# A change to a kernel

A Trainium2 kernel in raw Bass. Each change is traced through the code before it is run; then its result is given, and at the end why.

## The inputs

From the reference program:

~~~python
kernel_name = 'mk_gnn_resnorm_d2_gnn_r8_f70c3b'
~~~

The reference program's inputs, by name, type and shape:

~~~text
x: float32 [1250, 512]
src: int32 [21250]
dst: int32 [21250]
node_vec1: float32 [1250, 1]
L0_gnn_W1: float32 [512, 1024]
L0_gnn_b1: float32 [1024]
L0_gnn_W2: float32 [1024, 512]
L0_gnn_b2: float32 [512]
L0_gnn_eps: float32 [1]
L1_gnn_f_w1: float32 [64, 16]
L1_gnn_f_b1: float32 [16]
L1_gnn_f_w2: float32 [16, 16]
L1_gnn_f_b2: float32 [16]
L1_gnn_s1_w: float32 [4, 16, 512]
L1_gnn_s1_b: float32 [4, 512]
L1_gnn_b1_w: float32 [4, 16, 512]
L1_gnn_b1_b: float32 [4, 512]
L1_gnn_wq: float32 [4, 512, 512]
L1_gnn_bq: float32 [4, 512]
L1_gnn_wk: float32 [4, 512, 512]
L1_gnn_bk: float32 [4, 512]
L1_gnn_wv: float32 [4, 512, 512]
L1_gnn_bv: float32 [4, 512]
L1_gnn_wo: float32 [4, 512, 512]
L1_gnn_bo: float32 [4, 512]
L1_gnn_s2_w: float32 [4, 16, 512]
L1_gnn_s2_b: float32 [4, 512]
L1_gnn_b2_w: float32 [4, 16, 512]
L1_gnn_b2_b: float32 [4, 512]
L1_gnn_m_w1: float32 [4, 512, 512]
L1_gnn_m_b1: float32 [4, 512]
L1_gnn_m_w2: float32 [4, 512, 512]
L1_gnn_m_b2: float32 [4, 512]
~~~

## The kernel

This version passes the check below. Parts that the changes do not touch are left out, as marked.

~~~python
from contextlib import ExitStack
import numpy as np
import concourse.bass as bass
from concourse import mybir
ALU = mybir.AluOpType
ACT = mybir.ActivationFunctionType
AX = mybir.AxisListType
F32 = mybir.dt.float32
F32R = mybir.dt.float32r
BF16 = mybir.dt.bfloat16
F16 = mybir.dt.float16
I32 = mybir.dt.int32
P = 128
N = 1250
D = 512
E = 21250
H1 = 1024
L = 4
H = 4
KD = D // P
NT = -(-N // P)
NP = NT * P
ET = 125
NE = E // ET
# ... lines 25 to 28 left out
EPS = 1e-5
BANK = 512
ROUND = 12582912.0
TWO_PI = (6.28125, 0.0019353071693331003, 1.0253131677018246e-11)
# ... lines 33 to 44 stand in the diff
    n = jobs.index(job) + 1
    return jobs[:n] + [step] + jobs[n:]
def l0_jobs():
# ... lines 48 to 58 stand in the diff
    for i in range(NT + 1):
        mine = [(product, i, 0)] if i < NT else []
        if product != "Y":
            jobs += mine
        elif i >= 1:
            jobs.append(("N0", i - 1, 0))
# ... lines 65 to 77 left out
    jobs = after(turned_and_dense("WO", "M1", "M1"), ("WO", 0, 0), ("AV", 0, 0))
    jobs = [("OS", t, 0) for t in range(2)] + jobs
# ... lines 80 to 83 left out
    jobs = turned_and_dense(product, "Q", "Q")
    jobs = after(jobs, ("Q", 1, 1), ("W", "K", 0))
    jobs += [("K", m, g) for g in range(3) for m in range(KD)]
    jobs = after(jobs, ("K", KD - 1, 1), ("W", "V", 0))
    jobs += [("V", t, 0) for t in range(NT)]
    jobs = after(jobs, ("V", NT - 3, 0), ("S0", 0, 0))
    for gh in range(2):
        jobs = after(jobs, ("V", 2 + gh, 0), ("QP", gh, 0))
# ... lines 92 to 94 left out
class Counts:
    def __init__(self, jobs, before=None):
        self.jobs, self.products, self.before = jobs, [], before
        first = before.next_bank if before else 0
        self.made, self.act_out, self.dve_out, self.bank = {}, {}, {}, {}
        made, act, dve = before.end if before else (0, 0, 0)
        for kind, a, b in jobs:
# ... lines 102 to 122 left out
        self.made, self.act, self.dve, self.block = made, act, dve, block
def gnn_kernel(nc, x_in, src, dst, noise, W1, b1, W2, b2, eps0, f_w1, f_b1, f_w2, f_b2, s1_w, s1_b,
               b1_w, b1_b, wq, bq, wk, bk, wv, bv, wo, bo, s2_w, s2_b, b2_w, b2_b, m_w1, m_b1,
               m_w2, m_b2, out):
    l0 = Counts(l0_jobs())
# ... lines 128 to 134 left out
    U = len(UNITS)
# ... lines 136 to 159 left out
    x_first = nc.dram_tensor("x_first", (NT * P, D), F32, kind="Internal").ap()
    mask_dram = nc.dram_tensor("mask_dram", (NT, P, NP), F32, kind="Internal").ap()
    with ExitStack() as ctx:
        def sb(name, shape, dt=F32):
            return ctx.enter_context(nc.sbuf_tensor(name, shape, dt))
        def sem(name):
# ... lines 166 to 172 stand in the diff
        ve = sb("ve", [P, NT])
        half = sb("half", [P, 1])
        minus_one = sb("minus_one", [P, 1])
        small = sb("small", [P, 2, 4])
        rec_rows = sb("rec_rows", [P, 4, 32])
        eps1 = sb("eps1", [P, 1])
# ... lines 179 to 185 stand in the diff
        sb("slab", [P, sum(n for _, n in SLAB) // 4 + 8])
        offset = {}
        for name, size in SLAB:
            offset[name] = base
            base += size
        def at(part, plus, name, shape, dt=F32):
            return nc.alloc_sbuf_tensor_at(name, shape, dt, offset=offset[part] + plus)
        x = at("x", 0, "x", [P, NT, D])
        cond = at("cond", 0, "cond", [96, N], F32R)
# ... lines 195 to 197 left out
        v_low = at("x", 5120, "v_low", [P, NT, D], F32R)
# ... lines 199 to 203 left out
        q_parts = at("q_parts", 0, "q_parts", [P, 2, 2, 2 * P], F32R)
# ... lines 205 to 221 left out
        def turned_places(gh, half):
            first = HALVES[half][0]
            return slice(first + half * (gh % 2) * (NT // 2), first + half * (gh % 2) * (NT // 2) + NT // 2)
        y = at("y", 0, "y", [P, 3, D])
        film = at("film", 0, "film", [96, 2 * D], F32R)
        film_raw = at("film_raw", 0, "film_raw_t", [96, 2 * D])
# ... lines 228 to 234 stand in the diff
        mask_out = at("yp", 20480, "mask_out", [P, 2, NP])
# ... lines 236 to 242 stand in the diff
        idx_rows = at("yp", 14848, "idx_rows", [P, 4, ET], I32)
        idx_f = at("yp", 16896, "idx_f", [P, 4, ET])
        span = at("yp", 18944, "span", [P, 4, NT])
        tl = at("yp", 19200, "tl", [NT, 2, NE])
        tl_iota = at("yp", 20608, "tl_iota", [NT, NE])
        tl_i32 = at("yp", 21504, "tl_i32", [NT, NE], I32)
        parts = at("yp", 24896, "parts", [1, 3, NT])
        most = at("yp", 25024, "most", [1, 1])
        spans = at("yp", 24832, "spans", [P, 4])
        bounds = at("yp", 24576, "bounds", [NT, 4])
        edge_of = at("yp", 24640, "edge_of", [NT, 2])
# ... lines 254 to 264 stand in the diff
        w1_in, w2_in, b2_in = sem("w1_in"), sem("w2_in"), sem("b2_in")
        consts = sem("consts")
        idx_t, tiles_s = sem("idx_transposed"), sem("edge_tables")
        bounds_ready, bounds_turned = sem("bounds_ready"), sem("bounds_turned")
        dv = sem("dve_step")
        hot_ready, hot_used = sem("hot_ready"), sem("hot_used")
        gap_ready, dst_hot_ready, minus_dst_ready = sem("dst_gap_ready"), sem("dst_hot_ready"), sem("minus_dst_ready")
        counts_out = sem("counts_out")
        cond_dve, cond_act = sem("cond_dve"), sem("cond_act")
        made = sem("product_made")
# ... lines 275 to 281 stand in the diff
        padded, tails_clear = sem("padding_cleared"), sem("tails_clear")
        w_in = [sem("w_in_first"), sem("w_in_second")]
        w_high, w_ready = sem("w_high"), sem("w_ready")
        bqk_in, mb1_in, film_in = sem("bq_bk_in"), sem("m_b1_in"), sem("film_in")
        bv_in, bo_in, mb2_in = sem("bv_in"), sem("bo_in"), sem("m_b2_in")
        film_hi, film_ready = sem("film_high"), sem("film_ready")
        q_high, q_ready = sem("q_high"), sem("q_ready")
        o_high, o_ready = sem("o_high"), sem("o_ready")
        h_high, h_ready = sem("h_high"), sem("h_ready")
        scored, masked, negm_s, exp_done = sem("scored"), sem("masked"), sem("neg_max"), sem("exp_done")
        den_s, rec_ready, rec_turned, scaled = sem("denominator"), sem("reciprocal"), sem("reciprocal_turned"), sem("head_scaled")
        rec_clear = sem("reciprocals_cleared")
        rec_saved = [sem(f"reciprocal_saved_{n}") for n in range(2)]
        rep_in = [sem(f"reciprocal_spread_{n}") for n in range(4)]
        v_high, v_ready = sem("v_high"), sem("v_ready")
        x_spilled, x_back = sem("x_spilled"), [sem(f"x_back_{t}") for t in range(NT)]
        turned, p_high, p_ready, summed, head_out = sem("turned"), sem("weights_high"), sem("weights_ready"), sem("summed"), sem("head_out")
# ... lines 299 to 304 stand in the diff
        TILES_DONE = 13
        def all_edge_tiles(engine):
            found = []
            for j in range(0, NT, 4):
# ... lines 309 to 313 left out
        def edge_tiles(eng, packed):
            first = eng.snap(packed & (QUADS_AT - 1)).with_bounds(min_val=0, max_val=NE - 1)
            quads = eng.snap((packed >> 8) & (BEFORE_AT // QUADS_AT - 1)).with_bounds(min_val=1, max_val=NE // HOT + 1)
            before = eng.snap(packed >> 14).with_bounds(min_val=0, max_val=NT * (NE // HOT + 1))
            return first, quads, before
        @block.sync
        def _(sp):
            for a, ind in enumerate((src, dst)):
# ... lines 322 to 335 stand in the diff
                sp.dma_start(col_bias[:, n, :], b[i].rearrange("(m p) -> p m", p=P),
                             allow_slow_non_contiguous=True).then_inc(s_, 16)
            def load_row(n, b, i, s_):
                sp.dma_start(row_bias[:, n, :], b[bass.ds(i, 1)].broadcast_to([P, D])).then_inc(s_, 16)
            def load_film(i, sw, sb_, bw, bb):
                for c, (wt, bt) in enumerate(((sw, sb_), (bw, bb))):
                    for r in range(3):
                        sp.dma_start(film_raw[32 * r:32 * r + 16, c * D:(c + 1) * D], wt[i]).then_inc(film_in, 16)
                        sp.dma_start(film_raw[32 * r + 16:32 * r + 17, c * D:(c + 1) * D], bt[bass.ds(i, 1)]).then_inc(film_in, 16)
            def load_w(kind, wt, i):
                p = w_place(kind)
                sp.dma_start(w_raw[:, p, 1, :, :], wt[i].rearrange("(k p) n -> p k n", p=P)).then_inc(w_in[p], 16)
            load_col(0, bq, 0, bqk_in)
            load_col(1, bk, 0, bqk_in)
# ... lines 350 to 364 stand in the diff
            sp.wait_ge(l0_twice, 2 * NT)
            load_row(2, m_b2, 0, mb2_in)
            for t in range(NT):
                sp.wait_ge(l0_ready, t + 1)
# ... lines 369 to 460 left out
        def _(pool):
            nc.gpsimd.memset(ident[:], 0.0).then_inc(consts, 1)
            nc.gpsimd.memset(half[:], -0.5).then_inc(consts, 1)
            nc.gpsimd.memset(edge[:, 0, :], -1.0).then_inc(consts, 1)
            nc.gpsimd.memset(edge[:, 1, :], -1.0).then_inc(consts, 1)
            pool.wait_ge(consts, 4)
            nc.gpsimd.affine_select(out=ident_r[:], in_=ident[:], compare_op=ALU.not_equal, fill=1.0, base=0,
                                    pattern=[[-1, P]], channel_multiplier=1).then_inc(consts, 1)
            nc.gpsimd.iota(iota_n[:], [[1, NP]], base=0, channel_multiplier=0,
                           allow_small_or_imprecise_dtypes=True).then_inc(consts, 1)
            nc.gpsimd.iota(tl_i32[:], [[1, NE]], base=0, channel_multiplier=0).then_inc(consts, 1)
            nc.gpsimd.iota(edge_of_i[:], [[P, 2]], base=0, channel_multiplier=P).then_inc(consts, 1)
            nc.gpsimd.memset(earlier[:], 1.0).then_inc(consts, 1)
            pool.wait_ge(consts, CONSTS - 3)
# ... lines 475 to 481 stand in the diff
                pool.sem_inc(passed)
                nc.gpsimd.tensor_scalar(ve[0:R, t:t + 1], mv[0:R, t, 1:2], EPS, None, ALU.add).then_inc(ve_s, 1)
                pool.wait_ge(ve_s, n + 1)
                nc.gpsimd.tensor_tensor(rstd[0:R, t:t + 1], ve[0:R, t:t + 1], half[0:R, :], ALU.pow).then_inc(rstd_ready, 1)
            def split_film(n):
# ... lines 487 to 490 left out
                nc.gpsimd.tensor_tensor(film[64:96, :], film_raw[64:96, :], film[64:96, :].bitcast(F32),
                                        ALU.subtract).then_inc(film_ready, 1)
                pool.wait_ge(film_ready, n + 1)
            nc.gpsimd.memset(film_raw[:], 0.0).then_inc(padded, 1)
# ... lines 495 to 517 stand in the diff
                pool.wait_ge(dve_out, c.dve + jl.dve_out["FS", t, 0])
                nc.gpsimd.tensor_tensor(x[0:R, t, :], x[0:R, t, :], row_bias[0:R, row, :], ALU.add).then_inc(biased, 1)
            pool.wait_ge(x1_saved, 16 * NT)
            pool.wait_ge(bo_in, 16)
# ... lines 522 to 529 left out
            def reciprocal(u, i):
                gh, k = u // 2, u % 2
                R = rows(2 * (gh // H) + k)
                pool.wait_ge(exp_done, i * U + u + 1)
                pool.sem_inc(passed)
                nc.gpsimd.tensor_scalar(small[0:R, k, 3:4], small[0:R, k, 2:3], 0.5, None, ALU.max).then_inc(den_s, 1)
                pool.wait_ge(den_s, i * U + u + 1)
                nc.gpsimd.tensor_tensor(rec[0:R, gh % 2, k:k + 1], small[0:R, k, 3:4], minus_one[0:R, :],
                                        ALU.pow).then_inc(rec_ready, 1)
# ... lines 539 to 608 left out
        def _(act):
# ... lines 610 to 619 left out
            def dst_hots(j, t, quad):
# ... lines 621 to 625 left out
                nc.scalar.activation(hot[0:ET, HOT - 2:HOT, NP:NP + P], dst_gap[:], ACT.Relu, bias=1.0,
                                     scale=-1.0).then_inc(dst_hot_ready, 1)
# ... lines 628 to 630 left out
            def counts_copy(j, tiles_before):
# ... lines 632 to 634 left out
                nc.scalar.copy(counts[:, :, bass.ds(at_column, P)],
                               ps_flat[:, BANK * 3 * (j % 2):BANK * 3 * (j % 2) + NP].rearrange("p (i d) -> p i d", d=P)
                               ).then_inc(counts_out, 1)
            for j, packed in enumerate(all_edge_tiles(mybir.EngineType.Activation)):
                first, quads, before = edge_tiles(act, packed)
                dst_hots(j, first, before)
                if j:
                    counts_copy(j - 1, before)
# ... lines 643 to 663 stand in the diff
                                     bias=l0_bias[:, a:a + 1]).then_inc(act_out, 1)
            p_reg = act.alloc_register("p_reg")
            act.reg_mov(p_reg, 0)
            p_place = act.snap(p_reg).with_bounds(min_val=0, max_val=8)
            def q_part(gh, i, queries_out=None):
                g, h = gh // H, gh % H
                wd = rows(2 * g) + rows(2 * g + 1)
                if gh < 2:
                    act.wait_ge(dve_out, queries_out)
# ... lines 673 to 675 left out
            def split_head_outputs(t, i):
                R = rows(t)
                act.wait_ge(scaled, i * GH + (t // 2 + 1) * H)
                nc.scalar.copy(kh[:, 0, :, t * P:t * P + R], q[:, :, t * P:t * P + R]).then_inc(o_high, 1)
            def exp(u, i):
# ... lines 681 to 684 left out
                    act.wait_ge(rec_ready, i * U + u - 1)
                act.sem_inc(passed)
                to = s_first[:] if u == 0 else s[0:R, bass.ds(p_place + (u % 2) * NP, NP)]
                nc.scalar.activation(to, masked_of(u), ACT.Exp, bias=small[0:R, u % 2, 1:2],
# ... lines 689 to 694 stand in the diff
                    if kind == "S0":
                        exp(0, c.block + 1)
                    if kind == "QP":
                        q_part(a, c.block + 1, c.dve + jl.dve_out["Q", KD - 1, 2])
                    elif kind == "W":
# ... lines 700 to 702 left out
                        nc.scalar.copy(w[:, p, 0, :, :], w_raw[:, p, 1, :, :]).then_inc(w_high, 1)
# ... lines 704 to 706 left out
                    elif kind in ON_SCALAR:
                        act.wait_ge(made, c.made + jl.made[kind, a, b])
                        bank = ps[:, jl.bank[kind, a, b], :]
# ... lines 710 to 713 left out
                        elif kind == "K":
                            c0, cn = GROUPS[b]
# ... lines 716 to 719 left out
                        else:
                            c0, cn = GROUPS[b]
# ... lines 722 to 759 left out
        def _(dve):
            step = [0]
            def chain(ins):
                step[0] += 1
                ins.then_inc(dv, 1)
                dve.wait_ge(dv, step[0])
# ... lines 766 to 798 left out
            chain(nc.vector.tensor_tensor(beyond, beyond, first_tile, ALU.subtract))
            chain(nc.vector.tensor_scalar(beyond, beyond, 0.25, 0.375, ALU.mult, ALU.add))
            nc.vector.tensor_scalar(beyond, beyond, ROUND, ROUND, ALU.add, ALU.subtract).then_inc(bounds_ready, 1)
            dve.wait_ge(bounds_turned, 1)
            chain(nc.vector.tensor_copy(parts[:], ps[0:1, 7, 0:3 * NT].rearrange("p (a j) -> p a j", j=NT)))
            chain(nc.vector.scalar_tensor_tensor(parts[:, 0, :], parts[:, 1, :], float(QUADS_AT), parts[:, 0, :], ALU.mult, ALU.add))
# ... lines 805 to 811 stand in the diff
            def hots(j, t, n):
                for m in range(HOT):
                    dve.wait_ge(hot_used, n + m + 1)
                    src_hot = nc.vector.tensor_scalar(hot[0:ET, m, 0:NP], iota_n[0:ET],
# ... lines 816 to 821 left out
            for j, packed in enumerate(all_edge_tiles(mybir.EngineType.DVE)):
                first, quads, before = edge_tiles(dve, packed)
# ... lines 824 to 841 left out
            def mask_tile(t):
                if t == 0:
                    dve.wait_ge(counts_out, NT + 2)
                if t >= 2:
                    dve.wait_ge(mask_saved[t % 2], 16 * (t // 2))
                nc.vector.tensor_scalar(mask_log[:, t % 2, :], counts[:, t, :], 1.0, None, ALU.max).then_inc(mask_dve, 1)
                nc.vector.tensor_scalar(mask_out[:, t % 2, :], counts[:, t, :], 0.5, NOTHING, ALU.is_lt,
                                        ALU.mult).then_inc(mask_dve, 1)
                dve.wait_ge(mask_dve, 2 * t + 2)
                dve.wait_ge(mask_ln, t + 1)
                nc.vector.tensor_tensor(mask_out[:, t % 2, :], mask_out[:, t % 2, :], mask_log[:, t % 2, :],
# ... lines 853 to 895 stand in the diff
                if kind == "NB":
                    if (a, b) == (0, 0):
                        dve.wait_ge(act_out, l0.act_out["XT", NT - 1, 0])
# ... lines 899 to 913 stand in the diff
                dve.wait_ge(v_high, i * NT + t + 1)
                R = rows(t)
                nc.vector.tensor_tensor(v_low[0:R, t, :], v_sum[0:R, t, :], v[0:R, t, :].bitcast(F32),
                                        ALU.subtract).then_inc(v_ready, 1)
# ... lines 918 to 1094 left out
        def _(pe):
# ... lines 1096 to 1124 left out
            for a, (value, onto) in enumerate(((0, ident), (1, ident), (1, earlier))):
                mine = mm(ps[0:1, 7, a * NT:(a + 1) * NT], bounds[:, value:value + 1], onto[0:NT, 0:NT], start=True, stop=True)
# ... lines 1127 to 1133 left out
            def count_block(j, place, quads, before):
                pe.wait_ge(counts_out, j + 1)
                def quad(q, first):
                    n = q * HOT
                    for m in range(HOT):
# ... lines 1139 to 1141 left out
                        for i in range(NT):
                            c0 = place * 3 * BANK + i * P
                            mine = mm(ps_flat[:, c0:c0 + P], hot[0:ET, m, i * P:(i + 1) * P], hot[0:ET, m, NP:NP + P],
# ... lines 1145 to 1155 left out
            def neighbour_sums(left, right):
                for kind, a, b in l0.jobs:
                    if kind == "NB":
                        c0, cn = GROUPS[b]
                        bank = bank_of(l0, (kind, a, b), zero_now)
                        for n in range(2):
                            for k in range(NT):
                                R = rows(k)
                                if n == 1 and (a, b) == (0, 0):
                                    pe.wait_ge(x_split, k + 1)
                                mine = mm(bank[:, 0:cn], left[n](R, k)[:, a * P:(a + 1) * P], right(counts[0:R, k, c0:c0 + cn]),
                                          start=(n == 0 and k == 0), stop=(n == 1 and k == NT - 1))
                        mine.then_inc(made, 1)
            most_quads = pe.value_load(table[0:1, NT:NT + 1], min_val=1, max_val=NE // HOT + 1)
            with pe.If(most_quads <= EXACT // (HOT * ET)):
                neighbour_sums((lambda R, k: x_high[0:R, k, :], lambda R, k: x_low[0:R, k, :]), lambda part: part.bitcast(F32R))
# ... lines 1172 to 1204 stand in the diff
                gh = u // 2
                if k == 0:
                    pe.wait_ge(q_ready, i * GH + gh + 1)
                if u >= 1:
                    pe.wait_ge(masked, i * U + u)
                for b, (c0, cn) in enumerate(((0, 512), (512, 512), (1024, 256))):
                    mine = three_passes(ps[0:R, b, 0:cn], lambda n: q_parts[:, gh % 2, n, k * P:k * P + R],
                                        lambda n: kh[:, n, h, c0:c0 + cn])
                mine.then_inc(scored, 1)
            def weigh(gh, part, i):
# ... lines 1215 to 1224 left out
                for n, (a, b) in enumerate(((1, 0), (0, 0), (0, 1))):
                    if b == 1:
                        pe.wait_ge(p_ready, weights)
                    for t in HALVES[part]:
                        left = (v, v_low)[a][:, t, h * P:(h + 1) * P]
                        mine = mm(sums(gh, wd), left, pT[:, b, place + t, 0:wd], start=(n == 0 and t == 0),
# ... lines 1231 to 1233 left out
            def products(jl, c, norm):
                for kind, a, b in jl.jobs:
# ... lines 1236 to 1246 left out
                    bank = bank_of(jl, (kind, a, b), c)
                    if kind in ("FS", "FB"):
                        R = rows(a)
                        if a == 0 and kind == "FS":
                            pe.wait_ge(film_ready, norm + 1)
                            if jl is qkv0:
                                pe.wait_ge(cond_dve, 7)
                        c0 = 0 if kind == "FS" else D
                        mine = mm(bank[0:R, :], cond[:, a * P:a * P + R], film[:, c0:c0 + D], start=True, stop=True)
# ... lines 1256 to 1266 stand in the diff
                        for k in range(KD):
                            mine = nc.tensor.transpose(bank[:, k * P:k * P + R], y[0:R, a % 3, k * P:(k + 1) * P],
                                                       ident[0:R, 0:R])
                    elif kind in ("Q", "K", "M1"):
                        c0, cn = GROUPS[b]
# ... lines 1272 to 1274 left out
                        if a == 0 and kind != "K":
                            pe.wait_ge(dve_out, c.dve + jl.dve_out["T", TILES_OF[b][-1], 0])
                        for k in range(KD):
                            mine = three_passes(bank[:, 0:cn], lambda n: w[:, p, n, k, a * P:(a + 1) * P],
                                                lambda n: yT[:, n, k, c0:c0 + cn], k == 0, k == KD - 1)
                    else:
                        R = rows(a)
                        p = w_place(kind)
                        left = yT if kind == "V" else kh
# ... lines 1284 to 1289 left out
                        for k in range(KD):
                            mine = three_passes(bank[0:R, :], lambda n: left[:, n, k, a * P:a * P + R],
                                                lambda n: w[:, p, n, k, :], k == 0, k == KD - 1)
                    mine.then_inc(made, 1)
            def attention(c):
                i = c.block
                pe.wait_ge(dve_out, c.dve)
                for u, (g, h, k) in enumerate(UNITS):
# ... lines 1298 to 1303 left out
                    for half, tiles in enumerate(HALVES):
# ... lines 1305 to 1307 left out
                        for t in tiles:
                            if u:
                                mine = nc.tensor.transpose(turn[:, t - tiles[0], :].bitcast(F32R),
                                                           s_of(u)[:, t * P:(t + 1) * P].bitcast(F32R), ident_r[0:R, 0:R])
                            else:
                                mine = nc.tensor.transpose(turn[:, t - tiles[0], :], s_of(u)[:, t * P:(t + 1) * P], ident[0:R, 0:R])
# ... lines 1314 to 1343 left out
~~~

## The check

Each version is built for the chip and then run in the instruction-level simulator with its race detector on. The run must end, and the outputs must be finite and agree with the reference within bounds. A version can fail by a data race, a semaphore race, a deadlock, NaN or inf, wrong values, a read of memory that it has not written, or a refusal by the build. The simulator fills memory that was never written with NaN and refuses most reads of bytes that still belong to an earlier tile.

## Change 1, to the kernel above

~~~diff
--- before.py
+++ after.py
@@ -33,12 +33,14 @@
 GROUPS = [(0, 512), (512, 512), (1024, N - 1024)]
 TILES_OF = [range(0, 4), range(4, 8), range(8, NT)]
 NG = NT // 2
+QUARTERS = 4
+QUARTER = NP // QUARTERS
 UNITS = [(g, h, s) for g in range(NG) for h in range(H) for s in range(2)]
 def rows(t):
     return min(P, N - t * P)
 ON_SCALAR = ("XT", "H", "M1", "T", "K")
 ON_VECTOR = ("NB", "C1", "C2", "Y", "WO", "FS", "FB", "T", "M2", "Q", "K", "V")
-STEPS = ("W", "OS", "QP", "N0", "SIN", "EXP", "AV", "S0")
+STEPS = ("W", "OS", "QP", "N0", "SIN", "EXP", "AV", "S0", "W2", "HS")
 MASK_PLACE = (0, 1, 2, 3, 0, 2, 3, 0, 2, 3)
 HALVES = (range(0, NT // 2), range(NT // 2, NT))
 def after(jobs, job, step):
@@ -48,11 +50,16 @@
     jobs = [("XT", t, 0) for t in range(NT)]
     jobs += [("NB", m, g) for g in range(3) for m in range(KD)]
     jobs += [("H", m, g) for g in range(3) for m in range(H1 // P)]
-    for job, step in ((("H", 0, 2), "C2"), (("H", 1, 1), "C1")):
-        for g in (2, 1, 0):
-            jobs = after(jobs, job, (step, g, 0))
-    jobs = after(jobs, ("H", 7, 0), ("SIN", 0, 0))
-    jobs = after(jobs, ("H", 3, 1), ("EXP", 0, 0))
+    for n in range(QUARTERS - 1, -1, -1):
+        jobs = after(jobs, ("H", 1, 1), ("C2", n, 0))
+    for n in (1, 0):
+        jobs = after(jobs, ("H", 6, 0), ("C1", n, 0))
+    jobs = after(jobs, ("H", 4, 0), ("SIN", 0, 0))
+    jobs = after(jobs, ("H", 7, 0), ("EXP", 0, 0))
+    jobs = after(jobs, ("H", 2, 1), ("W2", 0, 0))
+    jobs = after(jobs, ("H", 7, 1), ("W2", 1, 0))
+    jobs = after(jobs, ("H", 3, 2), ("HS", 0, 0))
+    jobs = after(jobs, ("H", 7, 2), ("HS", 1, 0))
     return jobs
 def turned_and_dense(product, dense, weights):
     jobs = []
@@ -166,7 +173,7 @@
             return ctx.enter_context(nc.semaphore(name))
         ident_r = sb("ident", [P, P], F32R)
         ident = ident_r[:].bitcast(F32)
-        freq = sb("freq", [32, 2])
+        freq = sb("freq", [P, 2])
         stat6 = sb("stat6", [P, NT, 6])
         mv = sb("mv", [P, NT, 2])
         rstd = sb("rstd", [P, NT])
@@ -179,7 +186,7 @@
         table = sb("table", [1, NT + 1], I32)
         col_bias = sb("col_bias", [P, 3, KD])
         l0_bias = sb("l0_bias", [P, H1 // P])
-        f_bias = sb("f_bias", [16, 2])
+        f_bias = sb("f_bias", [QUARTERS * 16, 2])
         SLAB = [("x", 20480), ("v_low", 5120), ("cond", 5024), ("q", 20480), ("kh", 40960), ("v", 20480), ("yp", 40960), ("q_parts", 4096),
                 ("w", 32768), ("y", 6144), ("film", 4096), ("film_raw", 4096), ("row_bias", 6144)]
         base = -(-nc.sbuf_base // 32) * 32
@@ -228,7 +235,6 @@
         row_bias = at("row_bias", 0, "row_bias_t", [P, 3, D])
         relu_out = at("v", 0, "relu_out", [P, 2, D])
         counts = at("kh", 0, "counts", [P, NT, NP])
-        phase = at("yp", 20480, "phase", [64, 2, N])
         xT = at("q", 0, "xT", [P, KD, N])
         x_high = at("w", 0, "x_high", [P, NT, D], F32R)
         x_low = at("x", 0, "x_low", [P, NT, D], F32R)
@@ -236,7 +242,15 @@
         mask_log = at("yp", 30720, "mask_log", [P, 2, NP])
         hidden = at("kh", 0, "hidden", [P, H1 // P, N])
         w1_l0 = at("w", 20480, "w1_l0", [P, KD, H1])
+        w1_low = at("w", 20480, "w1_low", [P, KD, H1], F32R)
+        w1_high = at("yp", 0, "w1_high", [P, KD, H1], F32R)
+        rst_low = at("q", 0, "rst_low", [P, KD, N], F32R)
+        rst_high = [at(part, plus, f"rst_high_{n}", [P, KD, GROUPS[n][1]], F32R)
+                    for n, (part, plus) in enumerate((("v_low", 0), ("yp", 30720), ("yp", 16384)))]
         w2_l0 = at("w", 0, "w2_l0", [P, H1 // P, D])
+        w2_low = at("w", 0, "w2_low", [P, H1 // P, D], F32R)
+        w2_high = at("q", 0, "w2_high", [P, KD, N], F32R)
+        hid = at("v", 0, "hid", [P, 2, 2, H1 // P, P], F32R)
         x1 = at("v", 0, "x1", [P, NT, D])
         iota_n = at("yp", 0, "iota_n", [P, NP], F16)
         hot = at("yp", 2560, "hot", [P, HOT, NP + P], BF16)
@@ -254,11 +268,13 @@
         edge_of_i = at("yp", 24672, "edge_of_i", [NT, 2], I32)
         earlier = at("yp", 24704, "earlier", [NT, NT])
         rel = at("v", 0, "rel", [NT, 3, NE])
-        emb = at("v", 0, "emb", [64, KD, N])
+        emb = at("v", 13312, "emb", [P, 5, QUARTER])
+        cond_raw = at("yp", 20480, "cond_raw", [32, N])
         edge = at("film", 0, "edge", [ET, 2, NEP])
         minus_dst = at("v", 10240, "minus_dst", [ET, NEP])
         dst_gap = at("v", 12288, "dst_gap", [ET, 2, P])
-        f_mats = at("q_parts", 0, "f_mats", [64, 32])
+        f_first = at("q_parts", 0, "f_first", [P, 2, QUARTERS * 16])
+        f_second = at("q_parts", 512, "f_second", [QUARTERS * 16, QUARTERS, 16])
         ps = ctx.enter_context(nc.psum_tensor("ps", [P, 8, BANK], F32))
         ps_flat = ps[:].rearrange("p b c -> p (b c)")
         idx_in, x_in_s, small_in, noise_in = sem("idx_in"), sem("x_loaded"), sem("small_in"), sem("noise_in")
@@ -275,7 +291,12 @@
         act_out, dve_out = sem("copied_by_scalar"), sem("copied_by_vector")
         stat_s, mv_ready, rstd_ready, ve_s, biased = (
             sem("stats_made"), sem("mean_var_ready"), sem("rstd_ready"), sem("ve"), sem("bias_added"))
-        x_high_done, x_split, x_whole = sem("x_high"), sem("x_split"), sem("x_whole_again")
+        x_high_done, x_split, x_again = sem("x_high"), sem("x_split"), sem("x_loaded_again")
+        eps_in, cond_clear, freq_ready = sem("eps_in"), sem("cond_tiles_clear"), sem("freq_ready")
+        w1_high_done, w1_low_done = sem("w1_high"), sem("w1_low")
+        rst_high_done, rst_low_first, rst_low_done = sem("rst_high"), sem("rst_low_first"), sem("rst_low")
+        w2_high_done, w2_low_done = sem("w2_high"), sem("w2_low")
+        hid_high, hid_low = sem("hidden_high"), sem("hidden_low")
         l0_twice, l0_ready = sem("x_twice"), sem("l0_normed")
         mask_ln, mask_dve, mask_ready, mask_saved = sem("mask_ln"), sem("mask_dve"), sem("mask_ready"), [sem(f"mask_saved_{n}") for n in range(2)]
         mask_in = [sem(f"mask_in_{n}") for n in range(4)]
@@ -299,6 +320,8 @@
         x1_saved, x1_in, x1_late, added, y_out, out_s = sem("x1_saved"), sem("x1_in"), sem("x1_late"), sem("x1_added"), sem("y_out"), sem("out_written")
         passed = sem("passed_waits")
         block = ctx.enter_context(nc.Block())
+        def quarter(n):
+            return n * QUARTER, min(QUARTER, N - n * QUARTER)
         EXACT = 4096
         CONSTS = 12
         QUADS_AT, BEFORE_AT = 2 ** 8, 2 ** 14
@@ -322,14 +345,12 @@
                 r = ind.rearrange("(t e) -> t e", e=ET)
                 sp.dma_start(idx_rows[:, 2 * a, :], r[0:P]).then_inc(idx_in, 16)
                 sp.dma_start(idx_rows[0:NE - P, 2 * a + 1, :], r[P:NE]).then_inc(idx_in, 16)
-            sp.dma_start(x[:, 0:NT - 1, :], x_in[0:(NT - 1) * P].rearrange("(t p) d -> p t d", p=P)).then_inc(x_in_s, 16)
-            sp.dma_start(x[0:rows(NT - 1), NT - 1, :], x_in[(NT - 1) * P:N]).then_inc(x_in_s, 16)
-            sp.dma_start(f_mats[0:64, 0:16], f_w1[:, :]).then_inc(small_in, 16)
-            sp.dma_start(f_mats[0:16, 16:32], f_w2[:, :]).then_inc(small_in, 16)
-            sp.dma_start(f_bias[:, 0:1], f_b1.rearrange("(p o) -> p o", o=1)).then_inc(small_in, 16)
-            sp.dma_start(f_bias[:, 1:2], f_b2.rearrange("(p o) -> p o", o=1)).then_inc(small_in, 16)
-            sp.dma_start(eps1[:], eps0.rearrange("(o n) -> o n", o=1).broadcast_to([P, 1])).then_inc(small_in, 16)
-            sp.dma_start(l0_bias[:], b1.rearrange("(m p) -> p m", p=P), allow_slow_non_contiguous=True).then_inc(small_in, 16)
+            def load_x(s_):
+                sp.dma_start(x[:, 0:NT - 1, :], x_in[0:(NT - 1) * P].rearrange("(t p) d -> p t d", p=P)).then_inc(s_, 16)
+                sp.dma_start(x[0:rows(NT - 1), NT - 1, :], x_in[(NT - 1) * P:N]).then_inc(s_, 16)
+            load_x(x_in_s)
+            sp.dma_start(eps1[:], eps0.rearrange("(o n) -> o n", o=1).broadcast_to([P, 1])).then_inc(eps_in, 16)
+            sp.dma_start(l0_bias[:], b1.rearrange("(m p) -> p m", p=P), allow_slow_non_contiguous=True).then_inc(eps_in, 16)
             sp.dma_start(w1_l0[:], W1.rearrange("(k p) n -> p k n", p=P)).then_inc(w1_in, 16)
             sp.dma_start(row_bias[:, 2, :], b2.rearrange("(o n) -> o n", o=1).broadcast_to([P, D])).then_inc(b2_in, 16)
             def load_col(n, b, i, s_):
@@ -350,15 +371,25 @@
             load_col(2, m_b1, 0, mb1_in)
             load_row(0, bv, 0, bv_in)
             load_row(1, bo, 0, bo_in)
+            sp.wait_ge(cond_clear, 3)
+            for n in range(QUARTERS):
+                for half in range(2):
+                    sp.dma_start(f_first[32 * n:32 * n + 32, half, 16 * n:16 * n + 16],
+                                 f_w1[32 * half:32 * half + 32]).then_inc(small_in, 16)
+                sp.dma_start(f_second[16 * n:16 * n + 16, n, :], f_w2[:, :]).then_inc(small_in, 16)
+                sp.dma_start(f_bias[16 * n:16 * n + 16, 0:1], f_b1.rearrange("(p o) -> p o", o=1)).then_inc(small_in, 16)
+            sp.dma_start(f_bias[0:16, 1:2], f_b2.rearrange("(p o) -> p o", o=1)).then_inc(small_in, 16)
+            for n in range(QUARTERS):
+                c0, cn = quarter(n)
+                sp.dma_start(emb[32 * n:32 * n + 32, 0, 0:cn],
+                             noise[c0:c0 + cn].rearrange("n o -> o n").broadcast_to([32, cn])).then_inc(noise_in, 16)
             for t in range(NT):
                 sp.wait_ge(mask_ready, t + 1)
                 sp.dma_start(mask_dram[t], mask_out[:, t % 2, :]).then_inc(mask_saved[t % 2], 16)
-            for n in range(2):
-                sp.wait_ge(mask_saved[n], 16 * NT // 2)
-            sp.dma_start(phase[0:32, 0, :], noise.rearrange("n o -> o n").broadcast_to([32, N])).then_inc(noise_in, 16)
             sp.wait_ge(padded, 2)
             load_film(0, s1_w, s1_b, b1_w, b1_b)
-            sp.wait_ge(x_whole, NT)
+            sp.wait_ge(made, l0.made["NB", KD - 1, 2])
+            load_x(x_again)
             sp.dma_start(w2_l0[:], W2.rearrange("(k p) n -> p k n", p=P)).then_inc(w2_in, 16)
             sp.wait_ge(made, l0.end[0])
             load_w("Q", wq, 0)
@@ -475,7 +506,16 @@
             nc.gpsimd.affine_select(out=earlier[:], in_=earlier[:], compare_op=ALU.is_gt, fill=0.0, base=0,
                                     pattern=[[1, NT]], channel_multiplier=-1).then_inc(consts, 1)
             nc.gpsimd.memset(minus_one[:], -1.0).then_inc(consts, 1)
-            nc.gpsimd.iota(freq[:, 0:1].bitcast(I32), [[0, 1]], base=1, channel_multiplier=1).then_inc(consts, 1)
+            nc.gpsimd.iota(freq[0:32, 0:1].bitcast(I32), [[0, 1]], base=1, channel_multiplier=1).then_inc(consts, 1)
+            pool.wait_ge(consts, CONSTS)
+            for n in range(1, QUARTERS):
+                if n > 1:
+                    pool.wait_ge(freq_ready, n - 1)
+                nc.gpsimd.iota(freq[32 * n:32 * n + 32, 0:1].bitcast(I32), [[0, 1]], base=1, channel_multiplier=1).then_inc(freq_ready, 1)
+            pool.wait_ge(freq_ready, QUARTERS - 1)
+            nc.gpsimd.memset(f_first[:], 0.0).then_inc(cond_clear, 1)
+            nc.gpsimd.memset(f_second[:], 0.0).then_inc(cond_clear, 1)
+            nc.gpsimd.memset(emb[:, 0, :], 0.0).then_inc(cond_clear, 1)
             def rstd_of(t, n):
                 R = rows(t)
                 pool.wait_ge(mv_ready, n + 1)
@@ -495,23 +535,33 @@
             pool.wait_ge(padded, 1)
             nc.gpsimd.affine_select(out=film_raw[0:32, 0:D], in_=film_raw[0:32, 0:D], compare_op=ALU.not_equal, fill=1.0,
                                     base=-17, pattern=[[0, D]], channel_multiplier=1).then_inc(padded, 1)
-            pool.wait_ge(made, l0.made["NB", KD - 1, 2])
-            pool.wait_ge(x_in_s, 32)
+            for k in range(KD):
+                pool.wait_ge(w1_high_done, k + 1)
+                nc.gpsimd.tensor_tensor(w1_low[:, k, :], w1_l0[:, k, :], w1_high[:, k, :].bitcast(F32),
+                                        ALU.subtract).then_inc(w1_low_done, 1)
+            for m in range(KD):
+                pool.wait_ge(rst_high_done, m + 1)
+                nc.gpsimd.tensor_tensor(rst_low[:, m, 0:GROUPS[0][1]], q[:, m, 0:GROUPS[0][1]], rst_high[0][:, m, :].bitcast(F32),
+                                        ALU.subtract).then_inc(rst_low_first, 1)
+            def hidden_low(t):
+                R = rows(t)
+                pool.wait_ge(hid_high, t + 1)
+                nc.gpsimd.tensor_tensor(hid[:, t % 2, 1, :, 0:R], hidden[:, :, t * P:t * P + R],
+                                        hid[:, t % 2, 0, :, 0:R].bitcast(F32), ALU.subtract).then_inc(hid_low, 1)
+            pool.wait_ge(x_again, 32)
             pool.wait_ge(b2_in, 16)
             for t in range(NT):
                 xt = x[0:rows(t), t, :]
-                nc.gpsimd.tensor_tensor(xt, x_low[0:rows(t), t, :].bitcast(F32), x_high[0:rows(t), t, :].bitcast(F32),
-                                        ALU.add).then_inc(x_whole, 1)
-            for t in range(NT):
-                xt = x[0:rows(t), t, :]
-                if t == 0:
-                    pool.wait_ge(x_whole, NT)
                 nc.gpsimd.tensor_tensor(xt, xt, xt, ALU.add).then_inc(l0_twice, 1)
                 pool.wait_ge(l0_twice, 2 * t + 1)
                 nc.gpsimd.tensor_tensor(xt, xt, row_bias[0:rows(t), 2, :], ALU.add).then_inc(l0_twice, 1)
             split_film(0)
+            for t in range(2):
+                hidden_low(t)
             for t in range(NT):
                 rstd_of(t, y_stats(t))
+                if t + 2 < NT:
+                    hidden_low(t + 2)
                 rstd_of(t, n0_stats(t))
             def add_bias(t, jl, c, row):
                 R = rows(t)
@@ -643,21 +693,48 @@
                 with act.Fori(1, quads) as k:
                     dst_hots(j, act.snap(first + k * HOT), act.snap(before + k))
             counts_copy(NT - 1, act.snap(before + quads))
+            def rst_high_part(m, g):
+                c0, cn = GROUPS[g]
+                act.wait_ge(dve_out, l0.dve_out["NB", m, g])
+                nc.scalar.copy(rst_high[g][:, m, :], q[:, m, c0:c0 + cn]).then_inc(rst_high_done, 1)
+            def hidden_high(t):
+                R = rows(t)
+                act.wait_ge(act_out, l0.act_out["H", H1 // P - 1, min(t // 4, 2)])
+                nc.scalar.copy(hid[:, t % 2, 0, :, 0:R], hidden[:, :, t * P:t * P + R]).then_inc(hid_high, 1)
+            def w2_high_of(k):
+                return w2_high[:, k % KD, k // KD * D:(k // KD + 1) * D]
+            act.wait_ge(w1_in, 16)
             for t in range(NT):
                 act.wait_ge(mask_dve, 2 * t + 1)
                 nc.scalar.activation(mask_log[:, t % 2, :], mask_log[:, t % 2, :], ACT.Ln).then_inc(mask_ln, 1)
+                if t < KD:
+                    nc.scalar.copy(w1_high[:, t, :], w1_l0[:, t, :]).then_inc(w1_high_done, 1)
+                elif t < 2 * KD:
+                    rst_high_part(t - KD, 0)
+            act.wait_ge(mask_ready, NT)
+            for g in (1, 2):
+                for m in range(KD):
+                    rst_high_part(m, g)
+            act.wait_ge(eps_in, 32)
             for kind, a, b in l0.jobs:
                 if kind == "SIN":
                     act.wait_ge(cond_dve, 2)
-                    nc.scalar.activation(phase[0:32, 0, :], emb[0:32, 0, :], ACT.Sin).then_inc(cond_act, 1)
-                    nc.scalar.activation(phase[32:64, 0, :], emb[0:32, 1, :], ACT.Sin).then_inc(cond_act, 1)
+                    for n in (2, 3):
+                        nc.scalar.activation(emb[:, n, :], emb[:, n, :], ACT.Sin).then_inc(cond_act, 1)
                 if kind == "EXP":
                     act.wait_ge(cond_dve, 3)
-                    nc.scalar.activation(emb[0:16, 1, :], emb[0:16, 0, :], ACT.Exp, scale=-1.0).then_inc(cond_act, 1)
+                    nc.scalar.activation(emb[0:64, 1, :], emb[0:64, 0, :], ACT.Exp, scale=-1.0).then_inc(cond_act, 1)
+                if kind == "W2":
+                    act.wait_ge(made, l0.made["H", H1 // P - 1, a])
+                    act.wait_ge(w2_in, 16)
+                    for k in range(a * KD, a * KD + KD):
+                        nc.scalar.copy(w2_high_of(k), w2_l0[:, k, :]).then_inc(w2_high_done, 1)
+                if kind == "HS":
+                    if a == 1:
+                        act.wait_ge(dve_out, l0.dve_out["C2", QUARTERS - 1, 0])
+                    hidden_high(a)
                 if kind != "H":
                     continue
-                if (a, b) == (0, 0):
-                    act.wait_ge(mask_ready, NT)
                 act.wait_ge(made, l0.made[kind, a, b])
                 c0, cn = GROUPS[b]
                 nc.scalar.activation(hidden[:, a, c0:c0 + cn], ps[:, l0.bank[kind, a, b], 0:cn], ACT.Relu,
@@ -689,6 +766,9 @@
                                      accum_out=small[0:R, u % 2, 2:3]).then_inc(exp_done, 1)
             def products(jl, c, norm):
                 for kind, a, b in jl.jobs:
+                    if kind == "Y" and a + 2 < NT:
+                        act.wait_ge(made, jl.made[kind, a, b])
+                        hidden_high(a + 2)
                     if kind == "V":
                         act.wait_ge(dve_out, c.dve + jl.dve_out[kind, a, b])
                         nc.scalar.copy(v[0:rows(a), a, :], v_sum[0:rows(a), a, :]).then_inc(v_high, 1)
@@ -805,7 +885,7 @@
             chain(nc.vector.tensor_reduce(most[:], parts[:, 1, :], AX.X, ALU.max))
             chain(nc.vector.tensor_copy(table[:, NT:NT + 1], most[:]))
             nc.vector.scalar_tensor_tensor(table[:, 0:NT], parts[:, 2, :], float(BEFORE_AT), parts[:, 0, :], ALU.mult, ALU.add).then_inc(tiles_s, 1)
-            dve.wait_ge(small_in, 16 * 6)
+            dve.wait_ge(eps_in, 32)
             chain(nc.vector.tensor_scalar(eps1[:], eps1[:], 1.0, None, ALU.add))
             dve.wait_ge(tiles_s, TILES_DONE)
             dve.sem_inc(hot_used, HOT)
@@ -853,43 +933,57 @@
                                         ALU.add).then_inc(mask_ready, 1)
             def noise_phases():
                 step_of = freq[:, 1:2]
+                dve.wait_ge(freq_ready, QUARTERS - 1)
                 chain(nc.vector.tensor_copy(step_of, freq[:, 0:1].bitcast(I32)))
                 chain(nc.vector.tensor_scalar(step_of, step_of, float(np.float32(2.0 * np.pi / 16)), None, ALU.mult))
-                dve.wait_ge(noise_in, 16)
-                dve.wait_ge(made, l0.made["NB", KD - 1, 2])
-                ph, kk = phase[0:32, 0, :], phase[0:32, 1, :]
+                dve.wait_ge(noise_in, 16 * QUARTERS)
+                ph, kk = emb[:, 0, :], emb[:, 1, :]
                 chain(nc.vector.tensor_scalar(ph, ph, step_of, None, ALU.mult))
                 chain(nc.vector.tensor_scalar(kk, ph, float(1.0 / (2.0 * np.pi)), ROUND, ALU.mult, ALU.add))
                 chain(nc.vector.tensor_scalar(kk, kk, ROUND, None, ALU.subtract))
                 for part in TWO_PI:
                     chain(nc.vector.scalar_tensor_tensor(ph, kk, -part, ph, ALU.mult, ALU.add))
-                nc.vector.tensor_scalar(emb[0:32, 0, :], ph, 3.1415925, -3.1415925, ALU.min, ALU.max).then_inc(cond_dve, 1)
+                nc.vector.tensor_scalar(emb[:, 2, :], ph, 3.1415925, -3.1415925, ALU.min, ALU.max).then_inc(cond_dve, 1)
                 dve.wait_ge(cond_dve, 1)
-                chain(nc.vector.scalar_tensor_tensor(kk, emb[0:32, 0, :], -1.0, emb[0:32, 0, :], ALU.mult, ALU.max))
-                nc.vector.tensor_scalar(emb[0:32, 1, :], kk, -1.0, float(np.pi / 2), ALU.mult, ALU.add).then_inc(cond_dve, 1)
+                chain(nc.vector.scalar_tensor_tensor(kk, emb[:, 2, :], -1.0, emb[:, 2, :], ALU.mult, ALU.max))
+                nc.vector.tensor_scalar(emb[:, 3, :], kk, -1.0, float(np.pi / 2), ALU.mult, ALU.add).then_inc(cond_dve, 1)
             def silu():
-                dve.wait_ge(dve_out, l0.dve_out["C1", 2, 0])
+                dve.wait_ge(dve_out, l0.dve_out["C1", 1, 0])
                 dve.sem_inc(cond_dve, 1)
                 dve.wait_ge(cond_act, 3)
-                chain(nc.vector.tensor_scalar(emb[0:16, 1, :], emb[0:16, 1, :], 1.0, None, ALU.add))
-                chain(nc.vector.reciprocal(emb[0:16, 1, :], emb[0:16, 1, :]))
-                nc.vector.tensor_tensor(emb[0:16, 2, :], emb[0:16, 0, :], emb[0:16, 1, :], ALU.mult).then_inc(cond_dve, 1)
-                chain(nc.vector.memset(emb[0:32, 3, :], 1.0))
+                chain(nc.vector.tensor_scalar(emb[0:64, 1, :], emb[0:64, 1, :], 1.0, None, ALU.add))
+                chain(nc.vector.reciprocal(emb[0:64, 1, :], emb[0:64, 1, :]))
+                nc.vector.tensor_tensor(emb[0:64, 4, :], emb[0:64, 0, :], emb[0:64, 1, :], ALU.mult).then_inc(cond_dve, 1)
+                for n in range(2):
+                    dve.wait_ge(mask_saved[n], 16 * NT // 2)
+                chain(nc.vector.memset(cond_raw[:], 1.0))
             def condition_parts():
-                dve.wait_ge(dve_out, l0.dve_out["C2", 2, 0])
-                nc.vector.tensor_copy(cond[0:32, :], emb[0:32, 3, :]).then_inc(cond_dve, 1)
+                dve.wait_ge(dve_out, l0.dve_out["C2", QUARTERS - 1, 0])
+                nc.vector.tensor_copy(cond[0:32, :], cond_raw[:]).then_inc(cond_dve, 1)
                 dve.wait_ge(cond_dve, 5)
-                nc.vector.tensor_copy(cond[64:96, :], emb[0:32, 3, :]).then_inc(cond_dve, 1)
-                nc.vector.tensor_tensor(cond[32:64, :], emb[0:32, 3, :], cond[0:32, :].bitcast(F32),
+                nc.vector.tensor_copy(cond[64:96, :], cond_raw[:]).then_inc(cond_dve, 1)
+                nc.vector.tensor_tensor(cond[32:64, :], cond_raw[:], cond[0:32, :].bitcast(F32),
                                         ALU.subtract).then_inc(cond_dve, 1)
                 dve.wait_ge(cond_dve, 7)
+            def w2_low_parts():
+                for k in range(H1 // P):
+                    dve.wait_ge(w2_high_done, k + 1)
+                    high = w2_high[:, k % KD, k // KD * D:(k // KD + 1) * D].bitcast(F32)
+                    nc.vector.tensor_tensor(w2_low[:, k, :], w2_l0[:, k, :], high, ALU.subtract).then_inc(w2_low_done, 1)
+            def rst_low_parts():
+                for n, (g, m) in enumerate((g, m) for g in (1, 2) for m in range(KD)):
+                    c0, cn = GROUPS[g]
+                    dve.wait_ge(rst_high_done, KD + n + 1)
+                    nc.vector.tensor_tensor(rst_low[:, m, c0:c0 + cn], q[:, m, c0:c0 + cn], rst_high[g][:, m, :].bitcast(F32),
+                                            ALU.subtract).then_inc(rst_low_done, 1)
             for kind, a, b in l0.jobs:
                 if kind not in ON_VECTOR:
                     continue
                 if kind == "NB" and b * KD + a < NT:
                     mask_tile(b * KD + a)
-                c0, cn = GROUPS[b if kind == "NB" else a]
-                if (kind, a, b) == ("C1", 0, 0):
+                c0, cn = GROUPS[b] if kind == "NB" else quarter(a)
+                if (kind, a) == ("C1", 0):
+                    rst_low_parts()
                     noise_phases()
                 dve.wait_ge(made, l0.made[kind, a, b])
                 bank = ps[:, l0.bank[kind, a, b], :]
@@ -899,15 +993,16 @@
                     nc.vector.scalar_tensor_tensor(q[:, a, c0:c0 + cn], xT[:, a, c0:c0 + cn], eps1[:, 0:1],
                                                    bank[:, 0:cn], ALU.mult, ALU.add).then_inc(dve_out, 1)
                 elif kind == "C1":
-                    nc.vector.tensor_scalar(emb[0:16, 0, c0:c0 + cn], bank[0:16, 0:cn], f_bias[:, 0:1], None,
-                                            ALU.add).then_inc(dve_out, 1)
-                    if a == 2:
+                    nc.vector.tensor_scalar(emb[0:64, 0, a * QUARTER // 2:(a + 1) * QUARTER // 2], bank[0:64, 0:QUARTER // 2],
+                                            f_bias[0:64, 0:1], None, ALU.add).then_inc(dve_out, 1)
+                    if a == 1:
                         silu()
                 else:
-                    nc.vector.tensor_scalar(emb[0:16, 3, c0:c0 + cn], bank[0:16, 0:cn], f_bias[:, 1:2], None,
+                    nc.vector.tensor_scalar(cond_raw[0:16, c0:c0 + cn], bank[0:16, 0:cn], f_bias[0:16, 1:2], None,
                                             ALU.add).then_inc(dve_out, 1)
-                    if a == 2:
+                    if a == QUARTERS - 1:
                         condition_parts()
+                        w2_low_parts()
             nc.vector.memset(v[:, NT - 1, :].bitcast(F32), 0.0).then_inc(tails_clear, 1)
             nc.vector.memset(v_low[:, NT - 1, :].bitcast(F32), 0.0).then_inc(tails_clear, 1)
             def v_low_part(t, i):
@@ -1172,33 +1267,36 @@
             with pe.Else():
                 neighbour_sums((lambda R, k: x_high[0:R, k, :].bitcast(F32), lambda R, k: x_low[0:R, k, :].bitcast(F32)),
                                lambda part: part)
+            PARTS = ((1, 0), (0, 1), (0, 0))
+            def three_passes(to, left, right, first=True, final=True):
+                for n, (a, b) in enumerate(PARTS):
+                    mine = mm(to, left(a), right(b), start=first and n == 0, stop=final and n == 2)
+                return mine
             for kind, a, b in l0.jobs:
                 if kind in STEPS or kind in ("XT", "NB"):
                     continue
                 bank = bank_of(l0, (kind, a, b), zero_now)
                 if kind == "C1":
                     pe.wait_ge(cond_act, 2)
-                    pe.wait_ge(small_in, 16 * 6)
-                    c0, cn = GROUPS[a]
-                    mine = mm(bank[0:16, 0:cn], f_mats[0:64, 0:16], phase[0:64, 0, c0:c0 + cn], start=True, stop=True)
+                    pe.wait_ge(small_in, 16 * (4 * QUARTERS + 1))
+                    for n in range(2):
+                        mine = mm(bank[0:64, 0:QUARTER // 2], f_first[:, n, :],
+                                  emb[:, 2 + n, a * QUARTER // 2:(a + 1) * QUARTER // 2], start=(n == 0), stop=(n == 1))
                 elif kind == "C2":
                     pe.wait_ge(cond_dve, 4)
-                    c0, cn = GROUPS[a]
-                    mine = mm(bank[0:16, 0:cn], f_mats[0:16, 16:32], emb[0:16, 2, c0:c0 + cn], start=True, stop=True)
+                    cn = quarter(a)[1]
+                    mine = mm(bank[0:16, 0:cn], f_second[:, a, :], emb[0:64, 4, 0:cn], start=True, stop=True)
                 elif kind == "H":
                     c0, cn = GROUPS[b]
-                    if a == 0:
-                        pe.wait_ge(w1_in, 16)
-                        pe.wait_ge(dve_out, l0.dve_out["NB", KD - 1, b])
+                    if (a, b) == (0, 0):
+                        pe.wait_ge(w1_low_done, KD)
+                        pe.wait_ge(rst_low_first, KD)
+                    elif a == 0:
+                        pe.wait_ge(rst_low_done, KD * b)
                     for k in range(KD):
-                        mine = mm(bank[:, 0:cn], w1_l0[:, k, a * P:(a + 1) * P], q[:, k, c0:c0 + cn],
-                                  start=(k == 0), stop=(k == KD - 1))
+                        mine = three_passes(bank[:, 0:cn], lambda n: (w1_high, w1_low)[n][:, k, a * P:(a + 1) * P],
+                                            lambda n: (rst_high[b][:, k, :], rst_low[:, k, c0:c0 + cn])[n], k == 0, k == KD - 1)
                 mine.then_inc(made, 1)
-            PARTS = ((1, 0), (0, 1), (0, 0))
-            def three_passes(to, left, right, first=True, final=True):
-                for n, (a, b) in enumerate(PARTS):
-                    mine = mm(to, left(a), right(b), start=first and n == 0, stop=final and n == 2)
-                return mine
             def scores(u, i):
                 g, h, k = UNITS[u]
                 R = rows(2 * g + k)
@@ -1256,11 +1354,12 @@
                     elif kind == "Y":
                         R = rows(a)
                         if a == 0:
-                            pe.wait_ge(w2_in, 16)
-                        pe.wait_ge(act_out, l0.act_out["H", H1 // P - 1, min(a // 4, 2)])
+                            pe.wait_ge(w2_low_done, H1 // P)
+                        pe.wait_ge(hid_low, a + 1)
                         for k in range(H1 // P):
-                            mine = mm(bank[0:R, :], hidden[:, k, a * P:a * P + R], w2_l0[:, k, :], start=(k == 0),
-                                      stop=(k == H1 // P - 1))
+                            mine = three_passes(bank[0:R, :], lambda n: hid[:, a % 2, n, k, 0:R],
+                                                lambda n: (w2_high[:, k % KD, k // KD * D:(k // KD + 1) * D], w2_low[:, k, :])[n],
+                                                k == 0, k == H1 // P - 1)
                     elif kind == "T":
                         R = rows(a)
                         pe.wait_ge(dve_out, c.dve + jl.dve_out["FB", a, 0])
~~~

### Trace

1. Hunks in order.
   - Job list: C2 in four quarters, C1 in two, new steps W2 and HS.
   - `freq` goes to 128 rows and `f_bias` to 64.
   - `phase` is removed. `w1_low`/`w1_high`, `rst_low`/`rst_high`, `w2_low`/`w2_high` and `hid` are added.
   - `emb` moves to v+13312, `cond_raw` is at yp+20480, and `f_first`/`f_second` replace `f_mats`.
   - New semaphores; `x_whole` becomes `x_again`.
   - SP: new loads for the noise, the condition weights and a second x.
   - Pool: `freq` blocks, three memsets, low halves of w1, rst group 0 and hidden.
   - ACT: the high halves.
   - DVE: noise phases on 128 rows, low halves of w2 and rst groups 1 and 2.
   - PE: three passes for H and Y.

2. Job order. `after` inserts directly behind its job, so C2 lands as 0,1,2,3 behind H(1,1) and C1 as 0,1 behind H(6,0). PE runs H(0..6,0), C1 0, C1 1, H(7,0), H(0,1), H(1,1), C2 0..3, H(2,1) and so on. ACT meets SIN after H(4,0), EXP after H(7,0), W2 0 after H(2,1), W2 1 after H(7,1), HS 0 after H(3,2), HS 1 after H(7,2).

3. Can the l0 engines lock up? C1 waits for `cond_act` 2 from SIN, which needs `cond_dve` 2. DVE produces that in `noise_phases`, before its wait on C1. `rst_low_parts` runs first and needs `rst_high_done` 12, which ACT reaches before its job loop. EXP needs `cond_dve` 3, given after C1 1, which PE issues ahead of H(7,0). In the mask loop, ACT at t=4 waits for `mask_dve` 9. DVE raises it in `mask_tile(4)`, after NB(3,0), so `rst_high_part(0,0)` has its input. No cycle.

4. Can SP block? `cond_clear` 3 depends on Pool passing `consts` 12. Counting: four memsets, ident 5, three iotas 8, earlier 9, its select 10, minus_one 11, freq 12. That equals CONSTS. `freq_ready` runs 1, 2, 3 with waits of 1, 2 and 3. Pool needs nothing from SP up to there. `padded` 2 is raised before Pool's w1 waits. Closed.

5. DMA counts. `small_in`: per quarter two f_w1, one f_w2, one bias, plus one f_b2, so 17, matching `4 * QUARTERS + 1`. `noise_in` is 4 × 16, `eps_in` 2 × 16, `x_again` 2 × 16. Every wait asks for the full total, as the Trainium skill's DMA page requires, since partial counts show nothing landed.

6. Is unwritten memory read in the padded quarter? QUARTER is 320 and quarter 3 holds 290 columns. `memset(emb[:, 0, :], 0.0)` precedes the DMA through `cond_clear`, and every later plane is written over all 320 columns. `f_first` and `f_second` are zeroed before their blocks land. C1 writes columns 0:160 and 160:320 of 64 rows; C2 selects quarter a through the nonzero rows 16a..16a+15. The values match the old product.

7. Region v. `hid` is 2·2·8·128·4 = 16384 bytes; `emb` is 13312..19712. Slot 1's low half, 12288..16384, overlaps `emb` planes 0 to 2. It is written by `hidden_low(1)` after `hid_high` 2, and HS 1 has `act.wait_ge(dve_out, l0.dve_out["C2", QUARTERS - 1, 0])`. C2 follows every reader of planes 0..2. Slot 0 ends at 8192. `dst_gap` ends at exactly 13312, so Pool's early memset misses it. The tail memset of `v` at 18432 overlaps plane 4, but DVE has by then waited for the last C2. `relu_out` and `x1` also lie there; their uses are in left-out lines.

8. Region yp. `w1_high` covers 0..16384, over `iota_n` and `hot`. ACT writes it after `mask_dve` 1, which follows `counts_out` NT+2, and its own last count copy followed PE's use of `hot`. `rst_high_1` (30720..38912) lies on `mask_log` and `rst_high_2` on 16384..20000; both follow `mask_ready` NT. `cond_raw` lies on `mask_out`; `silu` waits for both `mask_saved` at 80, five saves each. Closed.

9. `rst_high_0` takes 8192 bytes from v_low, running 3072 bytes into `cond`. `condition_parts` writes `cond` after C2 is made, and PE issued all H(.,0) earlier. The PE page says matmuls complete in program order, so those reads are over.

10. In-place low halves. `rst_low` is [P, KD, N] at q; does `q` have the same stride? Its definition is left out. The NB line reads `xT` (stride N, same base) and writes `q` tile by tile; a stride of 1280 would clobber xT columns that group 1 still needs, so the passing code implies stride N. `w1_low` and `w2_low` match their sources' shapes, and each subtraction waits for its high copy.

11. `w2_high` goes into q columns 0:512 after made H(7,0), and 512:1024 after made H(7,1). Those are exactly the rst groups finished by then. `w2_l0` arrives at w 0 after NB is made, when `x_high` is dead; the second x load overwrites `x_low` under the same wait. The x_whole waits that went with the removed addition are no longer needed, since Pool no longer reads x_high.

12. Y pipeline. PE Y a waits for `hid_low` a+1. Tile 2: ACT waits for made Y 0 and copies into slot 0; Pool then writes the low half. Old readers of slot 0 are PE Y 0 and Pool's `hidden_low(0)`, which preceded it. Could Pool stall? Its order is y stats t, `hidden_low(t+2)`, n0 stats t. The low half needs only made Y t, and ACT reaches Y t before T t. The last tile is t=9, R=98, columns 1152..1250 of group 2, and `min(9 // 4, 2)` is 2. Progress holds. `jl.made` without `c.made` is sound here: Y jobs appear only with qkv0, whose counts go on from l0 and whose `c` is `zero_now`.

13. Operands: both sides of each three-pass product are F32R; the condition products are plain F32. GpSimd touches only SBUF. W2 and HS are in STEPS, so PE and DVE skip them. Semaphores grow by about a dozen; tensors lie inside the slab.

14. No fault is met in the printed lines. The riskiest access is `hid` slot 1 over `emb`, closed by HS 1's wait on the last C2. Remaining doubt lies in left-out users of v and q_parts. The forecast is a pass.

Verdict before the run: it passes the check (chance of passing: 77 in 100).

### Result

The version passed the check. It also gave the right result on a Trainium2 chip.

## Why change 1 passed

A near version failed with a data race:

~~~text
RaceCondition: Serialization hazard (Pool instruction with Q7 core 2 writing SBUF partitions 32-47 then Pool instruction with Q7 core 0 writing SBUF partitions 32-47): the earlier instruction is Pool instruction #16 and engine Pool is only synchronized with Pool instructions through #14 when the current instruction issues; two Q7 cores both reading, or both writing, the same 16 SBUF partitions at the same time can corrupt data and hang the Pool engine (seen on trn2 hardware). Make the Pool engine wait for the earlier instruction's completion before it issues the current one.
Earlier instruction:
[cut]
~~~

From that version to this one:

~~~diff
--- before.py
+++ after.py
@@ -508,6 +508,10 @@
             nc.gpsimd.memset(minus_one[:], -1.0).then_inc(consts, 1)
             nc.gpsimd.iota(freq[0:32, 0:1].bitcast(I32), [[0, 1]], base=1, channel_multiplier=1).then_inc(consts, 1)
+            pool.wait_ge(consts, CONSTS)
             for n in range(1, QUARTERS):
+                if n > 1:
+                    pool.wait_ge(freq_ready, n - 1)
                 nc.gpsimd.iota(freq[32 * n:32 * n + 32, 0:1].bitcast(I32), [[0, 1]], base=1, channel_multiplier=1).then_inc(freq_ready, 1)
+            pool.wait_ge(freq_ready, QUARTERS - 1)
             nc.gpsimd.memset(f_first[:], 0.0).then_inc(cond_clear, 1)
             nc.gpsimd.memset(f_second[:], 0.0).then_inc(cond_clear, 1)
~~~

The change's easiest break is on Pool. `minus_one` is a [P, 1] memset from partition 0, so its Q7 core 2 writes partitions 32-47. The new iota on `freq[32 * n:32 * n + 32, 0:1]` with n = 1 starts at partition 32, so its core 0 writes those same partitions. The message states the rule: two cores writing the same 16 partitions at once can corrupt data and hang Pool. The GPSIMD page adds that consecutive Pool instructions are no barrier between cores.

In the near version the last wait before the iota was `pool.wait_ge(consts, CONSTS - 3)`, value 9, reached at the memset of `earlier`. Two instructions later comes `minus_one`. That fits #14 and #16, so the earlier instruction is `minus_one`, although the message is cut before it names it: of the three Pool instructions after that wait's last increment, the select on `earlier` and the iota on `freq[0:32, 0:1]` do not reach partition 32.

`pool.wait_ge(consts, CONSTS)`, value 12, completes `minus_one` first. `pool.wait_ge(freq_ready, QUARTERS - 1)`, value 3, does the same before the memset of `f_first` from partition 0, whose cores 2 to 7 cover the three iotas' partitions. The iotas write disjoint partitions, so the waits between them are not what this rule needs. Removing only one of the waits was not run.

The trace in hindsight. The pass was reached without the risk that the near version shows. Step 4 recounted `consts` to 12 and `freq_ready` to 3 correctly, but only asked whether the waits can be met, never which Q7 cores write partitions 32-47. Step 14 named `hid` over `emb` instead; step 7's bytes for it recount correctly. One reason is false, in step 13: `STEPS` makes only PE skip W2 and HS, while DVE skips them by `if kind not in ON_VECTOR:`; the conclusion holds. Step 10 inferred the stride of `q`, whose definition is left out, and steps 7 and 14 left users of v and q_parts open; the pass settles those doubts for this version.

To carry over. When Pool instructions with different start partitions are added, map each one's Q7 cores from its own start, and look for a completion wait wherever two different cores touch the same 16 partitions, even if the tensors differ.
